# Expert-weight loads and their arrival semaphores in a raw cross-attention plus mixture-of-experts kernel

A Trainium2 kernel in raw Bass, reviewed for correctness before it was run.

## The reference

~~~python
import numpy as np
import jax
import jax.numpy as jnp
def _softmax(x, axis=-1):
    return jax.nn.softmax(x, axis=axis)
def _gelu(x):
    return jax.nn.gelu(x, approximate=True)
def _silu(x):
    return jax.nn.silu(x)
def _sigmoid(x):
    return jax.nn.sigmoid(x)
def _layernorm(x, axis=-1, eps=1e-05):
    m = jnp.mean(x, axis=axis, keepdims=True)
    v = jnp.var(x, axis=axis, keepdims=True)
    return (x - m) / jnp.sqrt(v + eps)
def _scatter_add(tgt, idx, src, axis=0):
    return tgt.at[idx].add(src)
def _segment_sum(src, seg, n):
    return jax.ops.segment_sum(src, seg, n)
kernel_name = 'mk_xattn_ffn_d1_seqx_r8_ed7b4d'
def setup_inputs(seed: int=0):
    np.random.seed(seed)
    _w = jnp.asarray
    def _rec_inputs():
        import jax
        import jax.numpy as jnp
        _rk = jax.random.key(seed)
        x = -0.0002928 + 1 * jax.random.normal(jax.random.fold_in(_rk, 1), (2, 512, 128), jnp.float32)
        _lenS = 512 - jax.random.randint(jax.random.fold_in(_rk, 7), (2,), 0, max(1, 512 // 4) + 1, jnp.int32)
        _lenS2 = 32 - jax.random.randint(jax.random.fold_in(_rk, 8), (2,), 0, max(1, 32 // 4) + 1, jnp.int32)
        _ctx_1024P = jax.random.normal(jax.random.fold_in(_rk, 11), (2, 16, 128), jnp.float32)
        _ctx_1024c = jax.random.dirichlet(jax.random.fold_in(_rk, 511), 0.3 * jnp.ones((16,), jnp.float32), (2, 32))
        _ctx_1024t = jnp.einsum('bsk,bkd->bsd', _ctx_1024c, _ctx_1024P)
        _ctx_1024t = _ctx_1024t * jax.lax.rsqrt(jnp.mean(jnp.square(_ctx_1024t)) + 1e-12) * 0.953939
        ctx_1024 = -1.39393e-06 + 0.999914 * (_ctx_1024t + 0.3 * jax.random.normal(jax.random.fold_in(_rk, 611), (2, 32, 128), jnp.float32))
        return (x, ctx_1024)
    x, ctx_1024 = _rec_inputs()
    def _L0_xattn_setup():
        import jax, jax.numpy as jnp
        import numpy as np
        N_HEADS = 16
        HIDDEN = 128
        HEAD = HIDDEN // N_HEADS
        key = jax.random.key(seed)
        ks = jax.random.split(key, 11)
        B, S, H = (2, 256, HIDDEN)
        s = 1.0 / np.sqrt(H)
        return {'query': jax.random.normal(ks[0], (B, S, H), jnp.float32), 'key': jax.random.normal(ks[1], (B, S, H), jnp.float32), 'value': jax.random.normal(ks[2], (B, S, H), jnp.float32), 'Wq': jax.random.normal(ks[3], (H, H), jnp.float32) * s, 'bq': jnp.zeros((H,), jnp.float32), 'Wk': jax.random.normal(ks[4], (H, H), jnp.float32) * s, 'bk': jnp.zeros((H,), jnp.float32), 'Wv': jax.random.normal(ks[5], (H, H), jnp.float32) * s, 'bv': jnp.zeros((H,), jnp.float32), 'Wo': jax.random.normal(ks[6], (H, H), jnp.float32) * s, 'bo': jnp.zeros((H,), jnp.float32)}
    _L0_xattn_all = _L0_xattn_setup()
    _L0_xattn_in = {k: v for k, v in _L0_xattn_all.items() if k in ('Wq', 'bq', 'Wk', 'bk', 'Wv', 'bv', 'Wo', 'bo')}
    del _L0_xattn_all
    def _L0_ffn_setup():
        import jax, jax.numpy as jnp
        import numpy as np
        H = 128
        I = 64
        E = 32
        TOP_K = 6
        N_GROUP = 8
        TOPK_GROUP = 4
        SCALE = 2.5
        N_SHARED = 2
        SI = I * N_SHARED
        B, S = (2, 128)
        key = jax.random.key(seed)
        ks = jax.random.split(key, 8)
        x = jax.random.normal(ks[0], (B, S, H), jnp.float32)
        gate_weight = jax.random.normal(ks[1], (E, H), jnp.float32) * 0.02
        e_score_correction_bias = jax.random.normal(ks[2], (E,), jnp.float32) * 0.01
        experts_gate_up = jax.random.normal(ks[3], (E, 2 * I, H), jnp.float32) * 0.02
        experts_down = jax.random.normal(ks[4], (E, H, I), jnp.float32) * 0.02
        shared_gate_w = jax.random.normal(ks[5], (SI, H), jnp.float32) * 0.02
        shared_up_w = jax.random.normal(ks[6], (SI, H), jnp.float32) * 0.02
        shared_down_w = jax.random.normal(ks[7], (H, SI), jnp.float32) * 0.02
        return {'x': x, 'gate_weight': gate_weight, 'e_score_correction_bias': e_score_correction_bias, 'experts_gate_up': experts_gate_up, 'experts_down': experts_down, 'shared_gate_w': shared_gate_w, 'shared_up_w': shared_up_w, 'shared_down_w': shared_down_w}
    _L0_ffn_all = _L0_ffn_setup()
    _L0_ffn_in = {k: v for k, v in _L0_ffn_all.items() if k in ('gate_weight', 'e_score_correction_bias', 'experts_gate_up', 'experts_down', 'shared_gate_w', 'shared_up_w', 'shared_down_w')}
    del _L0_ffn_all
    return {'x': x, 'ctx_1024': ctx_1024, 'L0_xattn_Wq': _L0_xattn_in['Wq'], 'L0_xattn_bq': _L0_xattn_in['bq'], 'L0_xattn_Wk': _L0_xattn_in['Wk'], 'L0_xattn_bk': _L0_xattn_in['bk'], 'L0_xattn_Wv': _L0_xattn_in['Wv'], 'L0_xattn_bv': _L0_xattn_in['bv'], 'L0_xattn_Wo': _L0_xattn_in['Wo'], 'L0_xattn_bo': _L0_xattn_in['bo'], 'L0_ffn_gate_weight': _L0_ffn_in['gate_weight'], 'L0_ffn_e_score_correction_bias': _L0_ffn_in['e_score_correction_bias'], 'L0_ffn_experts_gate_up': _L0_ffn_in['experts_gate_up'], 'L0_ffn_experts_down': _L0_ffn_in['experts_down'], 'L0_ffn_shared_gate_w': _L0_ffn_in['shared_gate_w'], 'L0_ffn_shared_up_w': _L0_ffn_in['shared_up_w'], 'L0_ffn_shared_down_w': _L0_ffn_in['shared_down_w']}
def reference(x, ctx_1024, L0_xattn_Wq, L0_xattn_bq, L0_xattn_Wk, L0_xattn_bk, L0_xattn_Wv, L0_xattn_bv, L0_xattn_Wo, L0_xattn_bo, L0_ffn_gate_weight, L0_ffn_e_score_correction_bias, L0_ffn_experts_gate_up, L0_ffn_experts_down, L0_ffn_shared_gate_w, L0_ffn_shared_up_w, L0_ffn_shared_down_w):
    import jax
    import jax.numpy as jnp
    def _L0_xattn_ref(query, key, value, Wq, bq, Wk, bk, Wv, bv, Wo, bo):
        import jax, jax.numpy as jnp
        import numpy as np
        N_HEADS = 16
        HIDDEN = 128
        HEAD = HIDDEN // N_HEADS
        B, Sq, H = query.shape
        Sk = key.shape[1]
        q = (query @ Wq + bq).reshape(B, Sq, N_HEADS, HEAD).transpose(0, 2, 1, 3)
        k = (key @ Wk + bk).reshape(B, Sk, N_HEADS, HEAD).transpose(0, 2, 1, 3)
        v = (value @ Wv + bv).reshape(B, Sk, N_HEADS, HEAD).transpose(0, 2, 1, 3)
        scores = jnp.einsum('bhqd,bhkd->bhqk', q, k) / np.sqrt(HEAD).astype(np.float32)
        attn = jax.nn.softmax(scores, axis=-1)
        out = jnp.einsum('bhqk,bhkd->bhqd', attn, v)
        out = out.transpose(0, 2, 1, 3).reshape(B, Sq, H)
        return out @ Wo + bo
    def _L0_ffn_ref(x, gate_weight, e_score_correction_bias, experts_gate_up, experts_down, shared_gate_w, shared_up_w, shared_down_w):
        import jax, jax.numpy as jnp
        import numpy as np
        H = 128
        I = 64
        E = 32
        TOP_K = 6
        N_GROUP = 8
        TOPK_GROUP = 4
        SCALE = 2.5
        N_SHARED = 2
        SI = I * N_SHARED
        B, S = (2, 128)
        b, s, h = x.shape
        xf = x.reshape(-1, h)
        T = xf.shape[0]
        logits = xf.astype(jnp.float32) @ gate_weight.astype(jnp.float32).T
        scores = jax.nn.sigmoid(logits)
        sfc = scores + e_score_correction_bias[None, :]
        gs = E // N_GROUP
        group_scores = sfc.reshape(T, N_GROUP, gs).max(axis=-1)
        _, gidx = jax.lax.top_k(group_scores, TOPK_GROUP)
        gmask = jnp.zeros((T, N_GROUP), bool).at[jnp.arange(T)[:, None], gidx].set(True)
        smask = jnp.repeat(gmask, gs, axis=1)
        masked = jnp.where(smask, sfc, 0.0)
        _, topk_idx = jax.lax.top_k(masked, TOP_K)
        tw = jnp.take_along_axis(scores, topk_idx, axis=1)
        tw = tw / (tw.sum(-1, keepdims=True) + 1e-20)
        tw = (tw * SCALE).astype(xf.dtype)
        combine = jnp.zeros((T, E), xf.dtype).at[jnp.arange(T)[:, None], topk_idx].add(tw)
        def expert_step(acc, inp):
            gu, dn, c = inp
            g = xf @ gu[:I].T
            u = xf @ gu[I:].T
            o = jax.nn.silu(g) * u @ dn.T
            return (acc + c[:, None] * o, None)
        routed, _ = jax.lax.scan(expert_step, jnp.zeros_like(xf), (experts_gate_up, experts_down, combine.T))
        sh = jax.nn.silu(xf @ shared_gate_w.T) * (xf @ shared_up_w.T)
        shared_out = sh @ shared_down_w.T
        return (routed + shared_out).reshape(b, s, h)
    x = x + _L0_xattn_ref(_layernorm(x, axis=-1), ctx_1024, ctx_1024, L0_xattn_Wq, L0_xattn_bq, L0_xattn_Wk, L0_xattn_bk, L0_xattn_Wv, L0_xattn_bv, L0_xattn_Wo, L0_xattn_bo)
    x = x + _L0_ffn_ref(_layernorm(x, axis=-1), L0_ffn_gate_weight, L0_ffn_e_score_correction_bias, L0_ffn_experts_gate_up, L0_ffn_experts_down, L0_ffn_shared_gate_w, L0_ffn_shared_up_w, L0_ffn_shared_down_w)
    return x
_drawn_inputs = setup_inputs
def setup_inputs(seed=0):
    import zlib
    import numpy as np
    out = dict(_drawn_inputs(seed))
    spreads = {'L0_xattn_bq': (0.0, 0.299),
     'L0_xattn_bk': (0.0, 0.8),
     'L0_xattn_bv': (0.0, 0.1),
     'L0_xattn_bo': (0.0, 0.1)}
    factors = {'L0_ffn_gate_weight': 8.0,
     'L0_ffn_e_score_correction_bias': 8.0,
     'L0_ffn_experts_gate_up': 8.0,
     'L0_ffn_experts_down': 8.0,
     'L0_ffn_shared_gate_w': 8.0,
     'L0_ffn_shared_up_w': 8.0,
     'L0_ffn_shared_down_w': 8.0}
    for name, (base, spread) in spreads.items():
        noise = np.random.default_rng([zlib.crc32(name.encode()), seed]).standard_normal(out[name].shape)
        drawn = base * np.exp(spread * noise) if base else spread * noise
        out[name] = jnp.asarray(drawn.astype(out[name].dtype))
    for name, factor in factors.items():
        out[name] = (out[name] * factor).astype(out[name].dtype)
    return out
~~~

## The kernel before

This version failed with a semaphore race:

~~~text
SemaphoreRace: DVE (I-512) waits for semaphore $103 w_in >= 16, which can be met by SP (I-54) (incremented it to 16) and also by SP (I-57) (incremented it to 64): on hardware the wait may pass after either.
~~~

~~~python
from contextlib import ExitStack
import concourse.bass as bass
from concourse import mybir
F32 = mybir.dt.float32
F32R = mybir.dt.float32r
BF16 = mybir.dt.bfloat16
ALU = mybir.AluOpType
ACT = mybir.ActivationFunctionType
AXIS_X = mybir.AxisListType.X
P = 128
B = 2
SEQ = 512
TPB = SEQ // P
T = B * SEQ
HEADS, HD, KEYS = 16, 8, 32
HPG = P // KEYS
HG = HEADS // HPG
VE_W = HPG * HD + HPG
EXPERTS, GROUPS, TOP_GROUPS, TOP_K = 32, 8, 4, 6
EPG = EXPERTS // GROUPS
ROUTE_SCALE = 2.5
INTER = 64
PAIRS = EXPERTS // 2
W_GU, W_D = 2 * P, P
W_PAIR = W_GU + W_D
LOOPS = (PAIRS - 2) // 2
PARTS = 3
EPS = 1e-5
SENTINEL = -3.0e38
TAKEN = 3.0e38
SMALL = [("ctx4T", B * P), ("wk", P), ("wv", P), ("wq", P), ("wo", P), ("bq", 1), ("bk", 1),
         ("bv", P), ("bo", P), ("gate", EXPERTS), ("ebias", EXPERTS)]
def columns(names):
    at, where = 0, {}
    for name, n in names:
        where[name] = (at, at + n)
        at += n
    return where, at
SMALL_AT, SMALL_W = columns(SMALL)
def xattn_moe(nc, x_tok, small_in, weights_in, out_t):
    ctx = ExitStack()
    with ctx:
        def sb(name, shape, dt=F32):
            return ctx.enter_context(nc.sbuf_tensor(name, shape, dt))
        def sem(name):
            return ctx.enter_context(nc.semaphore(name))
        x = sb("x", [P, T])
        small = sb("small", [P, SMALL_W])
        raw_w = sb("raw_w", [P, (PAIRS + 1) * W_PAIR])
        def part(name):
            return small[:, SMALL_AT[name][0]:SMALL_AT[name][1]]
        ident = sb("ident", [P, P])
        ident_bf = sb("ident_bf", [P, P], BF16)
        head_of_row = sb("head_of_row", [P, HEADS])
        local_head = sb("local_head", [P, HPG, HD])
        neg_pick = sb("neg_pick", [HEADS, HG, P])
        neg_pick_r = sb("neg_pick_r", [HEADS, HG, P], F32R)
        pick = sb("pick", [PARTS * EXPERTS, PAIRS * P], BF16)
        k_t = sb("k_t", [P, B * KEYS])
        k_hi = sb("k_hi", [P, B * KEYS], F32R)
        k_lo = sb("k_lo", [P, B * KEYS])
        kblk_hi = sb("kblk_hi", [P, B, HEADS, KEYS], F32R)
        kblk_lo = sb("kblk_lo", [P, B, HEADS, KEYS], F32R)
        v_rep = sb("v_rep", [P, B, P])
        v_ext = sb("v_ext", [P, B, HG, VE_W])
        wq_hi = sb("wq_hi", [P, P], F32R)
        wq_lo = sb("wq_lo", [P, P], F32R)
        stats = sb("stats", [P, B * TPB, 6])
        mv = sb("mv", [P, B * TPB, 2])
        var_e = sb("var_e", [P, B * TPB])
        rs_a = sb("rs_a", [P, B * TPB])
        rs_b = sb("rs_b", [P, B * TPB])
        rs_c = sb("rs_c", [P, B * TPB])
        rstd = sb("rstd", [P, B * TPB])
        xn = sb("xn", [P, T])
        xb = sb("xb", [P, T])
        xn_hi = sb("xn_hi", [P, T], F32R)
        xn_lo = sb("xn_lo", [P, T], F32R)
        q_hi = sb("q_hi", [P, T], F32R)
        q_lo = sb("q_lo", [P, T], F32R)
        smax = sb("smax", [P, B * TPB, HEADS])
        smax_t = sb("smax_t", [HEADS, T], F32R)
        probs = sb("probs", [P, B, HG, SEQ])
        rden = sb("rden", [P, B * TPB, HG, HPG])
        att = sb("att", [P, T])
        att_t = sb("att_t", [P, T])
        y = sb("y", [P, T])
        stats2 = sb("stats2", [P, B * TPB, 6])
        mv2 = sb("mv2", [P, B * TPB, 2])
        rstd2 = sb("rstd2", [P, B * TPB])
        yn = sb("yn", [P, T])
        yn_hi = sb("yn_hi", [P, T], F32R)
        yn_lo = sb("yn_lo", [P, T], F32R)
        gate_hi = sb("gate_hi", [P, EXPERTS], F32R)
        gate_lo = sb("gate_lo", [P, EXPERTS], F32R)
        exp_l = sb("exp_l", [P, B, TPB, EXPERTS])
        exp_1 = sb("exp_1", [P, B, TPB, EXPERTS])
        score = sb("score", [P, B, TPB, EXPERTS])
        sfc = sb("sfc", [P, B, TPB, EXPERTS])
        g_pad = GROUPS + TOP_GROUPS
        e_pad = EXPERTS + 8 - TOP_K
        g_max = sb("g_max", [P, B, TPB, g_pad])
        g_top = sb("g_top", [P, B, TPB, 8])
        g_mark = sb("g_mark", [P, B, TPB, g_pad])
        g_sel = sb("g_sel", [P, B, TPB, GROUPS])
        masked = sb("masked", [P, B, TPB, e_pad])
        e_top = sb("e_top", [P, B, TPB, 8])
        e_mark = sb("e_mark", [P, B, TPB, e_pad])
        chosen = sb("chosen", [P, B, TPB, EXPERTS])
        ch_sum = sb("ch_sum", [P, B, TPB])
        ch_sc = sb("ch_sc", [P, B, TPB])
        ch_rec = sb("ch_rec", [P, B, TPB])
        comb = sb("comb", [P, B, TPB, EXPERTS])
        comb_r1 = sb("comb_r1", [P, B, TPB, EXPERTS])
        comb_r2 = sb("comb_r2", [P, B, TPB, EXPERTS])
        comb3 = sb("comb3", [P, B, TPB, PARTS, EXPERTS], BF16)
        comb_t = sb("comb_t", [PARTS * EXPERTS, T], BF16)
        w_hi = [sb(f"w_hi{s}", [P, W_PAIR], F32R) for s in range(2)]
        w_lo = [sb(f"w_lo{s}", [P, W_PAIR], F32R) for s in range(2)]
        act_g = [sb(f"act_g{b}", [P, SEQ]) for b in range(B)]
        gu = [sb(f"gu{b}", [P, SEQ]) for b in range(B)]
        h = [sb(f"h{b}", [P, SEQ]) for b in range(B)]
        h_hi = [sb(f"h_hi{b}", [P, SEQ], F32R) for b in range(B)]
        h_lo = [sb(f"h_lo{b}", [P, SEQ], F32R) for b in range(B)]
        result = sb("result", [P, T])
        bank = [ctx.enter_context(nc.psum_tensor(f"bank{i}", [P, SEQ], F32)) for i in range(8)]
        kv_ps = bank[6]
        x_in = [sem(f"x_in{b}") for b in range(B)]
        small_in_s = sem("small_in")
        w_in = sem("w_in")
        out_done = sem("out_done")
        consts = sem("consts")
        pool_step = sem("pool_step")
        kblk_ready = sem("kblk_ready")
        vext_ready = sem("vext_ready")
        h_lo_ready = sem("h_lo_ready")
        act_step = sem("act_step")
        ln_exp = sem("ln_exp")
        xn_hi_ready = sem("xn_hi_ready")
        q_hi_ready = sem("q_hi_ready")
        probs_ready = sem("probs_ready")
        att_t_ready = sem("att_t_ready")
        yn_hi_ready = sem("yn_hi_ready")
        exp_l_ready = sem("exp_l_ready")
        comb_t_ready = sem("comb_t_ready")
        silu_ready = sem("silu_ready")
        h_hi_ready = sem("h_hi_ready")
        gu_hi_ready = sem("gu_hi_ready")
        d_hi_ready = sem("d_hi_ready")
        vec_step = sem("vec_step")
        kv_read = sem("kv_read")
        small_hi_ready = sem("small_hi_ready")
        var_ready = sem("var_ready")
        xn_ready = sem("xn_ready")
        xn_lo_ready = sem("xn_lo_ready")
        q_lo_ready = sem("q_lo_ready")
        smax_ready = sem("smax_ready")
        smax_t_ready = sem("smax_t_ready")
        att_ready = sem("att_ready")
        y_ready = sem("y_ready")
        yn_ready = sem("yn_ready")
        yn_lo_ready = sem("yn_lo_ready")
        comb3_ready = sem("comb3_ready")
        gu_ready = sem("gu_ready")
        h_ready = sem("h_ready")
        gu_lo_ready = sem("gu_lo_ready")
        d_lo_ready = sem("d_lo_ready")
        result_ready = sem("result_ready")
        kv_done = sem("kv_done")
        xn_t_done = sem("xn_t_done")
        q_done = sem("q_done")
        score_done = sem("score_done")
        smax_t_done = sem("smax_t_done")
        score_t_done = sem("score_t_done")
        av_done = sem("av_done")
        att_t_done = sem("att_t_done")
        proj_done = sem("proj_done")
        yn_t_done = sem("yn_t_done")
        logits_done = sem("logits_done")
        comb_t_done = sem("comb_t_done")
        gate_done = sem("gate_done")
        up_done = sem("up_done")
        spread_done = sem("spread_done")
        down_done = sem("down_done")
        def tile_of(tensor, b, t, w=P):
            i = b * TPB + t
            return tensor[:, i * w:(i + 1) * w]
        def row(tensor, b):
            return tensor[:, b * SEQ:(b + 1) * SEQ]
        block = ctx.enter_context(nc.Block())
        @block.sync
        def _(sp):
            for b in range(B):
                sp.dma_start(row(x, b), x_tok[:, b * SEQ:(b + 1) * SEQ]).then_inc(x_in[b], 16)
            cuts = [0, 3, 8, 13, PAIRS + 1]
            for lo, hi in zip(cuts, cuts[1:]):
                sp.dma_start(raw_w[:, lo * W_PAIR:hi * W_PAIR],
                             weights_in[:, lo * W_PAIR:hi * W_PAIR]).then_inc(w_in, 16)
            for b in range(B):
                sp.wait_ge(result_ready, b + 1)
                sp.dma_start(out_t[:, b * SEQ:(b + 1) * SEQ], row(result, b)).then_inc(out_done, 16)
            sp.wait_ge(out_done, 16 * B)
        @block.gpsimd
        def _(pool):
            steps = [0]
            def step(ins):
                steps[0] += 1
                ins.then_inc(pool_step, 1)
                pool.wait_ge(pool_step, steps[0])
            step(nc.gpsimd.memset(ident[:], 0.0))
            nc.gpsimd.affine_select(out=ident[:], in_=ident[:], compare_op=ALU.not_equal, fill=1.0, base=0,
                                    pattern=[[-1, P]], channel_multiplier=1).then_inc(consts, 1)
            step(nc.gpsimd.memset(head_of_row[:], 1.0))
            step(nc.gpsimd.affine_select(out=head_of_row[:], in_=head_of_row[:], compare_op=ALU.is_ge, fill=0.0,
                                         base=0, pattern=[[-HD, HEADS]], channel_multiplier=1))
            step(nc.gpsimd.affine_select(out=head_of_row[:], in_=head_of_row[:], compare_op=ALU.is_ge, fill=0.0,
                                         base=HD - 1, pattern=[[HD, HEADS]], channel_multiplier=-1))
            step(nc.gpsimd.memset(local_head[:], 1.0))
            step(nc.gpsimd.affine_select(out=local_head[:], in_=local_head[:], compare_op=ALU.is_ge, fill=0.0,
                                         base=0, pattern=[[-KEYS, HPG], [0, HD]], channel_multiplier=1))
            step(nc.gpsimd.affine_select(out=local_head[:], in_=local_head[:], compare_op=ALU.is_ge, fill=0.0,
                                         base=KEYS - 1, pattern=[[KEYS, HPG], [0, HD]], channel_multiplier=-1))
            pool.wait_ge(kv_read, 1)
            for b in range(B):
                for part_k, blk in ((k_hi[:].bitcast(F32), kblk_hi), (k_lo[:], kblk_lo)):
                    keys = part_k[:, b * KEYS:(b + 1) * KEYS].unsqueeze(1).broadcast_to([P, HEADS, KEYS])
                    heads = head_of_row[:].unsqueeze(2).broadcast_to([P, HEADS, KEYS])
                    nc.gpsimd.tensor_tensor(blk[:, b], keys, heads, ALU.mult).then_inc(kblk_ready, 1)
            pool.wait_ge(kv_read, 2)
            for b in range(B):
                mask = local_head[:].rearrange("p h d -> p (h d)").unsqueeze(1).broadcast_to([P, HG, HPG * HD])
                nc.gpsimd.tensor_tensor(v_ext[:, b, :, 0:HPG * HD],
                                        v_rep[:, b].rearrange("p (g c) -> p g c", g=HG), mask,
                                        ALU.mult).then_inc(vext_ready, 1)
                for g in range(HG):
                    nc.gpsimd.tensor_copy(v_ext[:, b, g, HPG * HD:VE_W],
                                          local_head[:, :, 0]).then_inc(vext_ready, 1)
            step(nc.gpsimd.memset(neg_pick[:], -1.0))
            step(nc.gpsimd.affine_select(out=neg_pick[:], in_=neg_pick[:].rearrange("p g (h k) -> p g h k", h=HPG),
                                         compare_op=ALU.is_equal, fill=0.0, base=0,
                                         pattern=[[-HPG, HG], [-1, HPG], [0, KEYS]], channel_multiplier=1))
            nc.gpsimd.tensor_copy(neg_pick_r[:], neg_pick[:]).then_inc(consts, 1)
            for b in range(B):
                pool.wait_ge(small_in_s, 16)
                pool.wait_ge(x_in[b], 16)
                nc.gpsimd.tensor_tensor(row(xb, b).rearrange("p (t f) -> p t f", t=TPB),
                                        row(x, b).rearrange("p (t f) -> p t f", t=TPB),
                                        part("bo").unsqueeze(1).broadcast_to([P, TPB, P]),
                                        ALU.add).then_inc(consts, 1)
            nc.gpsimd.tensor_copy(ident_bf[:], ident[:]).then_inc(consts, 1)
            step(nc.gpsimd.memset(pick[:], 0.0))
            for k in range(PARTS):
                step(nc.gpsimd.affine_select(out=pick[:], in_=pick[:], compare_op=ALU.not_equal, fill=1.0,
                                             base=-k * EXPERTS, pattern=[[-2, PAIRS], [-1, 2], [0, INTER]],
                                             channel_multiplier=1))
            step(nc.gpsimd.memset(g_max[:], SENTINEL))
            nc.gpsimd.memset(masked[:], SENTINEL).then_inc(consts, 1)
            def low_part(pair, b):
                pool.wait_ge(h_hi_ready, 2 * pair + b + 1)
                nc.gpsimd.tensor_tensor(h_lo[b][:], h[b][:], h_hi[b][:].bitcast(F32),
                                        ALU.subtract).then_inc(h_lo_ready, 1)
            low_part(0, 0)
            low_part(0, 1)
            with pool.Fori(0, PAIRS // 2) as it:
                for s in range(2):
                    for b in range(B):
                        low_part(it * 2 + (1 + s), b)
        @block.scalar
        def _(act):
            act.dma_start(small[:], small_in[:, :]).then_inc(small_in_s, 16)
            steps = [0]
            def step(ins):
                steps[0] += 1
                ins.then_inc(act_step, 1)
                act.wait_ge(act_step, steps[0])
            def inverse_root(n, b):
                v = slice(b * TPB, (b + 1) * TPB)
                act.wait_ge(var_ready, n)
                step(nc.scalar.activation(rs_b[:, v], var_e[:, v], ACT.Ln))
                nc.scalar.activation(rs_a[:, v], rs_b[:, v], ACT.Exp, scale=-0.5).then_inc(ln_exp, 1)
            for b in range(B):
                inverse_root(b + 1, b)
            for b in range(B):
                act.wait_ge(xn_t_done, b + 1)
                nc.scalar.activation(row(xn_hi, b), bank[b][:], ACT.Copy).then_inc(xn_hi_ready, 1)
            for b in range(B):
                act.wait_ge(q_done, b + 1)
                nc.scalar.activation(row(q_hi, b), bank[2 + b][:], ACT.Identity,
                                     bias=part("bq")).then_inc(q_hi_ready, 1)
            for b in range(B):
                for g in range(HG):
                    act.wait_ge(score_t_done, b * HG + g + 1)
                    nc.scalar.activation(probs[:, b, g], bank[4 + g][:], ACT.Exp).then_inc(probs_ready, 1)
            for b in range(B):
                act.wait_ge(att_t_done, b + 1)
                nc.scalar.activation(row(att_t, b), bank[2 + b][:], ACT.Copy).then_inc(att_t_ready, 1)
                inverse_root(B + b + 1, b)
            for b in range(B):
                act.wait_ge(yn_t_done, b + 1)
                nc.scalar.activation(row(yn_hi, b), bank[2 + b][:], ACT.Copy).then_inc(yn_hi_ready, 1)
                act.wait_ge(logits_done, b + 1)
                nc.scalar.activation(exp_l[:, b].rearrange("p t e -> p (t e)"), bank[6 + b][:, 0:TPB * EXPERTS],
                                     ACT.Exp, scale=-1.0).then_inc(exp_l_ready, 1)
            def silu(pair, b, first=False):
                act.wait_ge(gate_done, 2 * pair + b + 1)
                if not first:
                    act.wait_ge(gu_ready, 2 * pair + b - 1)
                nc.scalar.activation(act_g[b][:], bank[2 + b][:], ACT.Silu).then_inc(silu_ready, 1)
            def high_part(pair, b, first=False):
                act.wait_ge(h_ready, 2 * pair + b + 1)
                if not first:
                    act.wait_ge(down_done, 2 * pair + b - 1)
                nc.scalar.activation(h_hi[b][:], h[b][:], ACT.Copy).then_inc(h_hi_ready, 1)
            def weights_high(pair, slot, at, n, ready):
                nc.scalar.activation(w_hi[slot][:, at:at + n], raw_w[:, bass.ds(pair * W_PAIR + at, n)],
                                     ACT.Copy).then_inc(ready, 1)
            act.wait_ge(w_in, 16)
            weights_high(0, 0, 0, W_GU, gu_hi_ready)
            weights_high(0, 0, W_GU, W_D, d_hi_ready)
            weights_high(1, 1, 0, W_GU, gu_hi_ready)
            silu(0, 0, first=True)
            silu(0, 1, first=True)
            high_part(0, 0, first=True)
            for b in range(B):
                act.wait_ge(comb_t_done, b + 1)
                nc.scalar.activation(row(comb_t, b), bank[6 + b][:].bitcast(BF16)[0:PARTS * EXPERTS, SEQ:2 * SEQ],
                                     ACT.Copy).then_inc(comb_t_ready, 1)
            act.wait_ge(w_in, 16 * 4)
            def pair_steps(pair, slot, last=False):
                if not last:
                    act.wait_ge(up_done, 2 * pair)
                    weights_high(pair + 1, 1 - slot, 0, W_GU, gu_hi_ready)
                silu(pair, 0)
                act.wait_ge(h_ready, 2 * pair)
                nc.scalar.activation(h_hi[1][:], h[1][:], ACT.Copy).then_inc(h_hi_ready, 1)
                silu(pair, 1)
                weights_high(pair, slot, W_GU, W_D, d_hi_ready)
                high_part(pair, 0)
            with act.Fori(0, LOOPS) as it:
                for s in range(2):
                    pair_steps(it * 2 + (1 + s), 1 - s)
            pair_steps(PAIRS - 1, 1)
            pair_steps(PAIRS, 0, last=True)
            high_part(PAIRS, 1)
            act.wait_ge(down_done, 2 * PAIRS + 1)
            nc.scalar.activation(row(result, 0), bank[0][:], ACT.Copy).then_inc(result_ready, 1)
        @block.vector
        def _(dve):
            steps = [0]
            def mark(ins):
                steps[0] += 1
                ins.then_inc(vec_step, 1)
            def settle():
                dve.wait_ge(vec_step, steps[0])
            def step(ins):
                mark(ins)
                settle()
            def moments(src, st, out, b):
                for t in range(TPB):
                    mark(nc.vector.bn_stats(st[:, b * TPB + t], tile_of(src, b, t)))
                settle()
                for t in range(TPB):
                    mark(nc.vector.bn_aggr(out[:, b * TPB + t], st[:, b * TPB + t]))
                settle()
                v = slice(b * TPB, (b + 1) * TPB)
                nc.vector.tensor_scalar(var_e[:, v], out[:, v, 1], EPS, None, ALU.add).then_inc(var_ready, 1)
            def normalise(src, m, r, out, b, n, ready):
                v = slice(b * TPB, (b + 1) * TPB)
                dve.wait_ge(ln_exp, n)
                step(nc.vector.tensor_tensor(rs_b[:, v], rs_a[:, v], rs_a[:, v], ALU.mult))
                step(nc.vector.scalar_tensor_tensor(rs_c[:, v], rs_b[:, v], -0.5, var_e[:, v], ALU.mult, ALU.mult))
                step(nc.vector.scalar_tensor_tensor(r[:, v], rs_c[:, v], 1.5, rs_a[:, v], ALU.add, ALU.mult))
                for t in range(TPB):
                    i = b * TPB + t
                    nc.vector.tensor_scalar(tile_of(out, b, t), tile_of(src, b, t), m[:, i, 0:1], r[:, i:i + 1],
                                            ALU.subtract, ALU.mult).then_inc(ready, 1)
            for b in range(B):
                dve.wait_ge(x_in[b], 16)
                moments(x, stats, mv, b)
                if b == 0:
                    dve.wait_ge(small_in_s, 16)
                    mark(nc.vector.tensor_copy(wq_hi[:], part("wq")))
                    mark(nc.vector.tensor_copy(gate_hi[:], part("gate")))
                    settle()
                    nc.vector.tensor_tensor(wq_lo[:], part("wq"), wq_hi[:].bitcast(F32),
                                            ALU.subtract).then_inc(small_hi_ready, 1)
                    nc.vector.tensor_tensor(gate_lo[:], part("gate"), gate_hi[:].bitcast(F32),
                                            ALU.subtract).then_inc(small_hi_ready, 1)
                    dve.wait_ge(kv_done, 1)
                    step(nc.vector.tensor_scalar(k_t[:], kv_ps[:, 0:B * KEYS], part("bk"), HD ** -0.5,
                                                 ALU.add, ALU.mult))
                    step(nc.vector.tensor_copy(k_hi[:], k_t[:]))
                    nc.vector.tensor_tensor(k_lo[:], k_t[:], k_hi[:].bitcast(F32), ALU.subtract).then_inc(kv_read, 1)
                    nc.vector.tensor_tensor(v_rep[:], kv_ps[:, P:P + B * P].rearrange("p (b f) -> p b f", b=B),
                                            part("bv").unsqueeze(1).broadcast_to([P, B, P]),
                                            ALU.add).then_inc(kv_read, 1)
                normalise(x, mv, rstd, xn, b, b + 1, xn_ready)
            for b in range(B):
                dve.wait_ge(xn_hi_ready, b + 1)
                nc.vector.tensor_tensor(row(xn_lo, b), bank[b][:], row(xn_hi, b).bitcast(F32),
                                        ALU.subtract).then_inc(xn_lo_ready, 1)
            for b in range(B):
                dve.wait_ge(q_hi_ready, b + 1)
                nc.vector.scalar_tensor_tensor(row(q_lo, b), bank[2 + b][:], part("bq"), row(q_hi, b).bitcast(F32),
                                               ALU.add, ALU.subtract).then_inc(q_lo_ready, 1)
            for b in range(B):
                for t in range(TPB):
                    i = b * TPB + t
                    dve.wait_ge(score_done, i + 1)
                    nc.vector.tensor_reduce(out=smax[:, i], in_=bank[4 + t][:].rearrange("p (h k) -> p h k", k=KEYS),
                                            op=ALU.max, axis=AXIS_X).then_inc(smax_ready, 1)
                dve.wait_ge(smax_t_done, b + 1)
                nc.vector.tensor_copy(row(smax_t, b), bank[b][0:HEADS, :]).then_inc(smax_t_ready, 1)
            for b in range(B):
                for half, where in ((0, bank[2 + b]), (1, bank[b])):
                    i = b * TPB + 2 * half
                    dve.wait_ge(av_done, b * 2 + half + 1)
                    sums = where[:, 0:2 * HG * VE_W].rearrange("p (g c) -> p g c", c=VE_W)
                    dens = rden[:, i:i + 2].rearrange("p t g h -> p (t g) h")
                    step(nc.vector.reciprocal(dens, sums[:, :, HPG * HD:VE_W]))
                    nc.vector.tensor_tensor(
                        att[:, i * P:(i + 2) * P].rearrange("p (g h d) -> p g h d", h=HPG, d=HD),
                        sums[:, :, 0:HPG * HD].rearrange("p g (h d) -> p g h d", d=HD),
                        dens.unsqueeze(3).broadcast_to([P, 2 * HG, HPG, HD]), ALU.mult).then_inc(att_ready, 1)
            for b in range(B):
                dve.wait_ge(proj_done, b + 1)
                dve.wait_ge(consts, 4)
                nc.vector.tensor_tensor(row(y, b), bank[b][:], row(xb, b), ALU.add).then_inc(y_ready, 1)
                dve.wait_ge(y_ready, b + 1)
                moments(y, stats2, mv2, b)
                normalise(y, mv2, rstd2, yn, b, B + b + 1, yn_ready)
            def low_yn(b):
                dve.wait_ge(yn_hi_ready, b + 1)
                nc.vector.tensor_tensor(row(yn_lo, b), bank[2 + b][:], row(yn_hi, b).bitcast(F32),
                                        ALU.subtract).then_inc(yn_lo_ready, 1)
            def route(b):
                flat = "p t e -> p (t e)"
                dve.wait_ge(exp_l_ready, b + 1)
                step(nc.vector.tensor_scalar(exp_1[:, b], exp_l[:, b], 1.0, None, ALU.add))
                step(nc.vector.reciprocal(score[:, b], exp_1[:, b]))
                step(nc.vector.tensor_tensor(sfc[:, b], score[:, b],
                                             part("ebias").unsqueeze(1).broadcast_to([P, TPB, EXPERTS]), ALU.add))
                step(nc.vector.tensor_reduce(out=g_max[:, b, :, 0:GROUPS],
                                             in_=sfc[:, b].rearrange("p t (g e) -> p t g e", e=EPG),
                                             op=ALU.max, axis=AXIS_X))
                for t in range(TPB):
                    mark(nc.vector.max(g_top[:, b, t], g_max[:, b, t, 0:GROUPS]))
                settle()
                step(nc.vector.memset(g_top[:, b, :, TOP_GROUPS:8], SENTINEL))
                for t in range(TPB):
                    mark(nc.vector.match_replace(out=g_mark[:, b, t], in_to_replace=g_top[:, b, t],
                                                 in_values=g_max[:, b, t], imm_value=TAKEN))
                settle()
                step(nc.vector.tensor_scalar(g_sel[:, b], g_mark[:, b, :, 0:GROUPS], TAKEN, None, ALU.is_equal))
                step(nc.vector.tensor_tensor(
                    masked[:, b, :, 0:EXPERTS].rearrange("p t (g e) -> p t g e", e=EPG),
                    sfc[:, b].rearrange("p t (g e) -> p t g e", e=EPG),
                    g_sel[:, b].unsqueeze(3).broadcast_to([P, TPB, GROUPS, EPG]), ALU.mult))
                for t in range(TPB):
                    mark(nc.vector.max(e_top[:, b, t], masked[:, b, t, 0:EXPERTS]))
                settle()
                step(nc.vector.memset(e_top[:, b, :, TOP_K:8], SENTINEL))
                for t in range(TPB):
                    mark(nc.vector.match_replace(out=e_mark[:, b, t], in_to_replace=e_top[:, b, t],
                                                 in_values=masked[:, b, t], imm_value=TAKEN))
                settle()
                step(nc.vector.scalar_tensor_tensor(chosen[:, b], e_mark[:, b, :, 0:EXPERTS], TAKEN, score[:, b],
                                                    ALU.is_equal, ALU.mult))
                step(nc.vector.tensor_reduce(out=ch_sum[:, b], in_=chosen[:, b], op=ALU.add, axis=AXIS_X))
                step(nc.vector.tensor_scalar(ch_sc[:, b], ch_sum[:, b], 1e-20, 1.0 / ROUTE_SCALE, ALU.add, ALU.mult))
                step(nc.vector.reciprocal(ch_rec[:, b], ch_sc[:, b]))
                step(nc.vector.tensor_tensor(comb[:, b], chosen[:, b],
                                             ch_rec[:, b].unsqueeze(2).broadcast_to([P, TPB, EXPERTS]), ALU.mult))
                step(nc.vector.tensor_copy(comb3[:, b, :, 0], comb[:, b]))
                step(nc.vector.tensor_tensor(comb_r1[:, b], comb[:, b], comb3[:, b, :, 0], ALU.subtract))
                step(nc.vector.tensor_copy(comb3[:, b, :, 1], comb_r1[:, b]))
                step(nc.vector.tensor_tensor(comb_r2[:, b], comb_r1[:, b], comb3[:, b, :, 1], ALU.subtract))
                nc.vector.tensor_copy(comb3[:, b, :, 2], comb_r2[:, b]).then_inc(comb3_ready, 1)
            def weights_low(pair, slot, at, n, ready, hi_ready):
                dve.wait_ge(hi_ready, pair + 1)
                nc.vector.tensor_tensor(w_lo[slot][:, at:at + n], raw_w[:, bass.ds(pair * W_PAIR + at, n)],
                                        w_hi[slot][:, at:at + n].bitcast(F32), ALU.subtract).then_inc(ready, 1)
            def gated(pair, b, first=False):
                dve.wait_ge(silu_ready, 2 * pair + b + 1)
                dve.wait_ge(up_done, 2 * pair + b + 1)
                if not first:
                    dve.wait_ge(h_ready, 2 * pair + b - 1)
                nc.vector.tensor_tensor(gu[b][:], bank[4 + b][:], act_g[b][:], ALU.mult).then_inc(gu_ready, 1)
            def weighted(pair, b):
                dve.wait_ge(spread_done, 2 * pair + b - 1)
                dve.wait_ge(gu_ready, 2 * pair + b + 1)
                dve.wait_ge(h_lo_ready, 2 * pair + b - 1)
                nc.vector.tensor_tensor(h[b][:], bank[6 + b][:], gu[b][:], ALU.mult).then_inc(h_ready, 1)
            low_yn(0)
            low_yn(1)
            dve.wait_ge(w_in, 16)
            weights_low(0, 0, 0, W_GU, gu_lo_ready, gu_hi_ready)
            weights_low(0, 0, W_GU, W_D, d_lo_ready, d_hi_ready)
            weights_low(1, 1, 0, W_GU, gu_lo_ready, gu_hi_ready)
            dve.wait_ge(consts, 6)
            for b in range(B):
                route(b)
            for b in range(B):
                gated(0, b, first=True)
                dve.wait_ge(gu_ready, b + 1)
                nc.vector.tensor_copy(h[b][:], gu[b][:]).then_inc(h_ready, 1)
            dve.wait_ge(w_in, 16 * 4)
            def pair_steps(pair, slot, last=False):
                if not last:
                    weights_low(pair + 1, 1 - slot, 0, W_GU, gu_lo_ready, gu_hi_ready)
                gated(pair, 0)
                weighted(pair, 0)
                gated(pair, 1)
                weights_low(pair, slot, W_GU, W_D, d_lo_ready, d_hi_ready)
                weighted(pair, 1)
            with dve.Fori(0, LOOPS) as it:
                for s in range(2):
                    pair_steps(it * 2 + (1 + s), 1 - s)
            pair_steps(PAIRS - 1, 1)
            pair_steps(PAIRS, 0, last=True)
            dve.wait_ge(down_done, 2 * PAIRS + 2)
            nc.vector.tensor_copy(row(result, 1), bank[1][:]).then_inc(result_ready, 1)
        @block.tensor
        def _(pe):
            def wide(out, pairs, start=True, stop=True):
                for n, (lhs_t, rhs) in enumerate(pairs):
                    last = nc.tensor.matmul(out, lhs_t, rhs, start=start and n == 0,
                                            stop=stop and n == len(pairs) - 1)
                return last
            pe.wait_ge(small_in_s, 16)
            ctx_t = part("ctx4T").rearrange("p (b r k) -> p b r k", b=B, r=HPG)
            nc.tensor.matmul(kv_ps[:, 0:B * KEYS], part("wk"), ctx_t[:, :, 0, :], start=True, stop=True)
            for b in range(B):
                last = nc.tensor.matmul(kv_ps[:, P + b * P:P + (b + 1) * P], part("ctx4T")[:, b * P:(b + 1) * P],
                                        part("wv"), start=True, stop=True)
            last.then_inc(kv_done, 1)
            for b in range(B):
                for t in range(TPB):
                    pe.wait_ge(xn_ready, b * TPB + t + 1)
                    if b == 0 and t == 0:
                        pe.wait_ge(consts, 1)
                    last = nc.tensor.transpose(bank[b][:, t * P:(t + 1) * P], tile_of(xn, b, t), ident[:])
                last.then_inc(xn_t_done, 1)
            pe.wait_ge(small_hi_ready, 1)
            for b in range(B):
                pe.wait_ge(xn_hi_ready, b + 1)
                pe.wait_ge(xn_lo_ready, b + 1)
                wide(bank[2 + b][:], [(wq_hi[:], row(xn_hi, b)), (wq_hi[:], row(xn_lo, b)),
                                      (wq_lo[:], row(xn_hi, b))]).then_inc(q_done, 1)
            pe.wait_ge(kblk_ready, 4)
            pe.wait_ge(consts, 2)
            for b in range(B):
                for t in range(TPB):
                    if b == 0:
                        pe.wait_ge(q_hi_ready, 1)
                    else:
                        pe.wait_ge(q_hi_ready, 2)
                        pe.wait_ge(probs_ready, (b - 1) * HG + t + 1)
                    nc.tensor.matmul(bank[4 + t][:], tile_of(q_hi, b, t),
                                     kblk_hi[:, b].rearrange("p h k -> p (h k)"),
                                     start=True, stop=True).then_inc(score_done, 1)
                for t in range(TPB):
                    i = b * TPB + t
                    pe.wait_ge(smax_ready, i + 1)
                    if t == 0:
                        pe.wait_ge(xn_lo_ready, b + 1)
                    last = nc.tensor.transpose(bank[b][0:HEADS, t * P:(t + 1) * P], smax[:, i], ident[:])
                last.then_inc(smax_t_done, 1)
                pe.wait_ge(q_lo_ready, b + 1)
                pe.wait_ge(smax_t_ready, b + 1)
                for g in range(HG):
                    hs = slice(g * HPG, (g + 1) * HPG)
                    k_h = kblk_hi[:, b, hs].rearrange("p h k -> p (h k)")
                    k_l = kblk_lo[:, b, hs].rearrange("p h k -> p (h k)")
                    wide(bank[4 + g][:], [(k_h, row(q_hi, b)), (k_h, row(q_lo, b)), (k_l, row(q_hi, b)),
                                          (neg_pick_r[:, g], row(smax_t, b))]).then_inc(score_t_done, 1)
            pe.wait_ge(vext_ready, B * (1 + HG))
            for b in range(B):
                for half, where in ((0, bank[2 + b]), (1, bank[b])):
                    for t2 in range(2):
                        t = 2 * half + t2
                        for g in range(HG):
                            pe.wait_ge(probs_ready, b * HG + g + 1)
                            at = (t2 * HG + g) * VE_W
                            last = nc.tensor.matmul(where[:, at:at + VE_W], probs[:, b, g, t * P:(t + 1) * P],
                                                    v_ext[:, b, g], start=True, stop=True)
                    last.then_inc(av_done, 1)
            for b in range(B):
                pe.wait_ge(att_ready, 2 * b + 2)
                for t in range(TPB):
                    last = nc.tensor.transpose(bank[2 + b][:, t * P:(t + 1) * P], tile_of(att, b, t), ident[:])
                last.then_inc(att_t_done, 1)
            for b in range(B):
                pe.wait_ge(att_t_ready, b + 1)
                for t in range(TPB):
                    last = nc.tensor.matmul(bank[b][:, t * P:(t + 1) * P], tile_of(att_t, b, t), part("wo"),
                                            start=True, stop=True)
                last.then_inc(proj_done, 1)
            for b in range(B):
                for t in range(TPB):
                    pe.wait_ge(yn_ready, b * TPB + t + 1)
                    last = nc.tensor.transpose(bank[2 + b][:, t * P:(t + 1) * P], tile_of(yn, b, t), ident[:])
                last.then_inc(yn_t_done, 1)
            pe.wait_ge(small_hi_ready, 2)
            for b in range(B):
                pe.wait_ge(yn_hi_ready, b + 1)
                pe.wait_ge(yn_lo_ready, b + 1)
                for t in range(TPB):
                    out = bank[6 + b][:, t * EXPERTS:(t + 1) * EXPERTS]
                    last = wide(out, [(tile_of(yn_hi, b, t), gate_hi[:]), (tile_of(yn_hi, b, t), gate_lo[:]),
                                      (tile_of(yn_lo, b, t), gate_hi[:])])
                last.then_inc(logits_done, 1)
            def gate_up(pair, b, slot):
                g, u = slice(0, P), slice(P, W_GU)
                for where, w, done in ((bank[2 + b], g, gate_done), (bank[4 + b], u, up_done)):
                    if done is gate_done:
                        waits = silu_ready
                    else:
                        waits = gu_ready
                    if not (isinstance(pair, int) and pair == 0):
                        pe.wait_ge(waits, 2 * pair + b - 1)
                    wide(where[:], [(w_hi[slot][:, w], row(yn_hi, b)), (w_hi[slot][:, w], row(yn_lo, b)),
                                    (w_lo[slot][:, w], row(yn_hi, b))]).then_inc(done, 1)
            def spread(pair, b):
                pe.wait_ge(h_ready, 2 * pair + b - 1)
                nc.tensor.matmul(bank[6 + b][:], pick[:, bass.ds((pair - 1) * P, P)], row(comb_t, b),
                                 start=True, stop=True).then_inc(spread_done, 1)
            def down(pair, b, slot, start=False, stop=False):
                pe.wait_ge(h_lo_ready, 2 * pair + b + 1)
                w = slice(W_GU, W_PAIR)
                wide(bank[b][:], [(w_hi[slot][:, w], h_hi[b][:]), (w_hi[slot][:, w], h_lo[b][:]),
                                  (w_lo[slot][:, w], h_hi[b][:])], start=start, stop=stop).then_inc(down_done, 1)
            pe.wait_ge(gu_lo_ready, 1)
            for b in range(B):
                gate_up(0, b, 0)
            for b in range(B):
                pe.wait_ge(comb3_ready, b + 1)
                if b == 0:
                    pe.wait_ge(consts, 5)
                for t in range(TPB):
                    last = nc.tensor.transpose(
                        bank[6 + b][:].bitcast(BF16)[0:PARTS * EXPERTS, SEQ + t * P:SEQ + (t + 1) * P],
                        comb3[:, b, t].rearrange("p k e -> p (k e)"), ident_bf[:])
                last.then_inc(comb_t_done, 1)
            def pair_steps(pair, slot, first=False):
                pe.wait_ge(gu_lo_ready, pair + 1)
                for b in range(B):
                    gate_up(pair, b, slot)
                    if first:
                        pe.wait_ge(comb_t_ready, b + 1)
                    spread(pair, b)
                    if b == 0:
                        pe.wait_ge(d_lo_ready, pair)
                    down(pair - 1, b, 1 - slot, start=first)
                    if first:
                        for t in range(TPB):
                            nc.tensor.matmul(bank[b][:, t * P:(t + 1) * P], tile_of(y, b, t), ident[:],
                                             start=False, stop=False)
            pe.wait_ge(consts, 6)
            pair_steps(1, 1, first=True)
            pair_steps(2, 0)
            with pe.Fori(1, LOOPS) as it:
                for s in range(2):
                    pair_steps(it * 2 + (1 + s), 1 - s)
            pair_steps(PAIRS - 1, 1)
            pair_steps(PAIRS, 0)
            pe.wait_ge(d_lo_ready, PAIRS + 1)
            for b in range(B):
                down(PAIRS, b, 0, stop=True)
def kernel(**inputs):
    import numpy as _np
    import concourse.bacc as _bacc
    from concourse import mybir as _mybir
    from concourse.bass_utils import run_bass_kernel_spmd as _run
    a = {k.removeprefix("L0_"): _np.asarray(v) for k, v in inputs.items()}
    x_tok = a["x"].reshape(B * TPB, P, P).transpose(1, 0, 2).reshape(P, T)
    ctx_t = a["ctx_1024"].transpose(2, 0, 1)
    over = lambda v: _np.broadcast_to(v[None, :], (P, v.shape[0]))
    small = {
        "ctx4T": _np.broadcast_to(ctx_t[:, :, None, :], (P, B, HPG, KEYS)).reshape(P, B * P),
        "wk": a["xattn_Wk"], "wv": a["xattn_Wv"], "wq": a["xattn_Wq"], "wo": a["xattn_Wo"],
        "bq": a["xattn_bq"][:, None], "bk": a["xattn_bk"][:, None],
        "bv": over(a["xattn_bv"]), "bo": over(a["xattn_bo"]),
        "gate": a["ffn_gate_weight"].T, "ebias": over(a["ffn_e_score_correction_bias"]),
    }
    gu = a["ffn_experts_gate_up"].reshape(PAIRS, 2, 2, INTER, P).transpose(4, 0, 2, 1, 3).reshape(P, PAIRS, W_GU)
    down = a["ffn_experts_down"].transpose(0, 2, 1).reshape(PAIRS, P, P).transpose(1, 0, 2)
    shared = _np.concatenate([a["ffn_shared_gate_w"].T, a["ffn_shared_up_w"].T, a["ffn_shared_down_w"].T], axis=1)
    weights = _np.concatenate([shared, _np.concatenate([gu, down], axis=2).reshape(P, PAIRS * W_PAIR)], axis=1)
    arrays = {
        "x_tok": x_tok,
        "small": _np.concatenate([small[name] for name, _ in SMALL], axis=1),
        "weights": weights,
    }
    arrays = {k: _np.ascontiguousarray(v) for k, v in arrays.items()}
    nc = _bacc.Bacc("TRN2", target_bir_lowering=False, num_devices=1)
    aps = [nc.dram_tensor(f"{k}_dram", v.shape, _mybir.dt.from_np(v.dtype), kind="ExternalInput").ap()
           for k, v in arrays.items()]
    out_t = nc.dram_tensor("out_t_dram", (P, T), _mybir.dt.float32, kind="ExternalOutput").ap()
    xattn_moe(nc, *aps, out_t)
    r = _run(nc, [{f"{k}_dram": v for k, v in arrays.items()}], core_ids=[0])
    return r.results[0]["out_t_dram"].T.reshape(B, SEQ, P)
~~~

## The change

The weights arrive in four DMA pieces, and a consumer must know that the piece it reads has landed. The change replaces the one shared counter with one semaphore per piece, all cut from the module-level list `W_CUTS`. ScalarE and VectorE wait for the first piece before the shared expert and the first routed pair. They wait for the other three pieces before the main pair loop, so the late pieces still load under the attention phase.

~~~diff
--- before.py
+++ after.py
@@ -24,8 +24,9 @@
 W_GU, W_D = 2 * P, P
 W_PAIR = W_GU + W_D
 LOOPS = (PAIRS - 2) // 2
 PARTS = 3
+W_CUTS = [0, 3, 8, 13, PAIRS + 1]
 EPS = 1e-5
 SENTINEL = -3.0e38
 TAKEN = 3.0e38
 SMALL = [("ctx4T", B * P), ("wk", P), ("wv", P), ("wq", P), ("wo", P), ("bq", 1), ("bk", 1),
@@ -126,9 +127,9 @@
         bank = [ctx.enter_context(nc.psum_tensor(f"bank{i}", [P, SEQ], F32)) for i in range(8)]
         kv_ps = bank[6]
         x_in = [sem(f"x_in{b}") for b in range(B)]
         small_in_s = sem("small_in")
-        w_in = sem("w_in")
+        w_in = [sem(f"w_in{n}") for n in range(len(W_CUTS) - 1)]
         out_done = sem("out_done")
         consts = sem("consts")
         pool_step = sem("pool_step")
         kblk_ready = sem("kblk_ready")
@@ -191,12 +192,11 @@
         @block.sync
         def _(sp):
             for b in range(B):
                 sp.dma_start(row(x, b), x_tok[:, b * SEQ:(b + 1) * SEQ]).then_inc(x_in[b], 16)
-            cuts = [0, 3, 8, 13, PAIRS + 1]
-            for lo, hi in zip(cuts, cuts[1:]):
+            for n, (lo, hi) in enumerate(zip(W_CUTS, W_CUTS[1:])):
                 sp.dma_start(raw_w[:, lo * W_PAIR:hi * W_PAIR],
-                             weights_in[:, lo * W_PAIR:hi * W_PAIR]).then_inc(w_in, 16)
+                             weights_in[:, lo * W_PAIR:hi * W_PAIR]).then_inc(w_in[n], 16)
             for b in range(B):
                 sp.wait_ge(result_ready, b + 1)
                 sp.dma_start(out_t[:, b * SEQ:(b + 1) * SEQ], row(result, b)).then_inc(out_done, 16)
             sp.wait_ge(out_done, 16 * B)
@@ -313,9 +313,9 @@
                 nc.scalar.activation(h_hi[b][:], h[b][:], ACT.Copy).then_inc(h_hi_ready, 1)
             def weights_high(pair, slot, at, n, ready):
                 nc.scalar.activation(w_hi[slot][:, at:at + n], raw_w[:, bass.ds(pair * W_PAIR + at, n)],
                                      ACT.Copy).then_inc(ready, 1)
-            act.wait_ge(w_in, 16)
+            act.wait_ge(w_in[0], 16)
             weights_high(0, 0, 0, W_GU, gu_hi_ready)
             weights_high(0, 0, W_GU, W_D, d_hi_ready)
             weights_high(1, 1, 0, W_GU, gu_hi_ready)
             silu(0, 0, first=True)
@@ -324,9 +324,10 @@
             for b in range(B):
                 act.wait_ge(comb_t_done, b + 1)
                 nc.scalar.activation(row(comb_t, b), bank[6 + b][:].bitcast(BF16)[0:PARTS * EXPERTS, SEQ:2 * SEQ],
                                      ACT.Copy).then_inc(comb_t_ready, 1)
-            act.wait_ge(w_in, 16 * 4)
+            for arrived in w_in[1:]:
+                act.wait_ge(arrived, 16)
             def pair_steps(pair, slot, last=False):
                 if not last:
                     act.wait_ge(up_done, 2 * pair)
                     weights_high(pair + 1, 1 - slot, 0, W_GU, gu_hi_ready)
@@ -492,9 +493,9 @@
                 dve.wait_ge(h_lo_ready, 2 * pair + b - 1)
                 nc.vector.tensor_tensor(h[b][:], bank[6 + b][:], gu[b][:], ALU.mult).then_inc(h_ready, 1)
             low_yn(0)
             low_yn(1)
-            dve.wait_ge(w_in, 16)
+            dve.wait_ge(w_in[0], 16)
             weights_low(0, 0, 0, W_GU, gu_lo_ready, gu_hi_ready)
             weights_low(0, 0, W_GU, W_D, d_lo_ready, d_hi_ready)
             weights_low(1, 1, 0, W_GU, gu_lo_ready, gu_hi_ready)
             dve.wait_ge(consts, 6)
@@ -503,9 +504,10 @@
             for b in range(B):
                 gated(0, b, first=True)
                 dve.wait_ge(gu_ready, b + 1)
                 nc.vector.tensor_copy(h[b][:], gu[b][:]).then_inc(h_ready, 1)
-            dve.wait_ge(w_in, 16 * 4)
+            for arrived in w_in[1:]:
+                dve.wait_ge(arrived, 16)
             def pair_steps(pair, slot, last=False):
                 if not last:
                     weights_low(pair + 1, 1 - slot, 0, W_GU, gu_lo_ready, gu_hi_ready)
                 gated(pair, 0)
~~~

## The check

The check is the build for the chip, then a run in the instruction-level simulator with its race detector on. The run must end, and the outputs must be finite and agree with the reference within bounds. The ways it can end:

A. it passes
B. a data race: two accesses to the same memory (SBUF, PSUM or DRAM) that nothing orders, a PSUM bank conflict among them
C. a semaphore race: a wait that different increments can meet, or an increment or clear that is not ordered with a wait and can change what the wait sees
D. deadlock or hang: instructions wait on each other for ever, whether the build finds the cycle, the simulator stops, or the run times out
E. NaN or inf turns up in an output or on the way
F. wrong values: finite, but they differ from the reference by more than the check allows
G. a read of memory that was never written or still holds another tile's data, or an access out of bounds
H. the build refuses the kernel: no space, an operand or instruction that the hardware rules do not allow, or a check of the builder such as low-precision accumulation
I. the chip stops the program with an error

## The review, before the run

**Weight loads (the changed area).** Each `w_in[n]` receives one `then_inc(w_in[n], 16)`, so `wait_ge(w_in[0], 16)` can be met only by the DMA of pairs 0 to 2. The Trainium skill's DMA page gives the reason for this form: a DMA's 16 counts come from engines that finish independently, so DMAs in flight together should not share a semaphore. Before the loop only pairs 0 and 1 are read. Both engines wait on `w_in[1:]` before pairs 3 to 16. No use of the old scalar `w_in` remains, and three more semaphores bring the total to about 60. Safe.

**Weight slots.** `weights_high(pair + 1, 1 - slot, …)` follows `up_done >= 2*pair`, which is the last gate/up of pair-1 on that slot. The down columns are rewritten after `silu(pair, 1)`, whose `gate_done >= 2*pair+2` lies behind `down(pair-2, 1)` in PE order. The `w_lo` writes inherit both orders through `gu_hi_ready` and `d_hi_ready`. Safe.

**h, h_hi, h_lo.**
- `weighted` waits `h_lo_ready >= 2*pair+b-1`, so both GpSimd and ScalarE have finished with the old `h[b]`.
- The `h_hi[1]` copy has no `down_done` wait. It follows `silu(pair, 0)`, and `gate_done >= 2*pair+1` implies `down(pair-2, 1)` finished.
- `h_lo[b]` inherits the same order through `h_hi_ready`. Safe.

**PSUM.** Banks 2/3 are released by `silu_ready`, banks 4/5 by `gu_ready` and banks 6/7 by `h_ready`. Each wait is `2*pair+b-1`, the index of the previous pair. Banks 0/1 open with one `start=first` matmul over all 512 columns, and the residual matmuls accumulate with `start=False`. At the end ScalarE reads bank 0 while PE may still write bank 1, which is a different bank.

**Counts.**
- GpSimd makes 2 + 8·4 = 34 low parts.
- ScalarE makes 1 + 16·2 + 1 = 34 high parts.
- `down_done` reaches 34.
- `gu_hi_ready` and `d_hi_ready` reach 17.
- PE covers pairs 1, 2, 3 to 14, 15 and 16.
- Tracing pairs 0 to 2 and pair 16 finds no cycle of waits.

**Values.** The padded `match_replace` uses four sentinels against four pads, and two against two. `pick`, the gate/up and down layouts and the 2.5 scale agree with the reference. The three-term hi/lo products protect the top-k choice. `g_max` and `masked` pads are filled before `consts >= 6`.

**Semaphores fed by more than one producer.** Most semaphores are incremented by a single engine, so their counts name one event. `out_done` has two DMAs, but its only wait is for the full 32. The exception is `result_ready`:
- ScalarE, after `act.wait_ge(down_done, 2 * PAIRS + 1)` (33), copies bank 0 to `row(result, 0)` with `then_inc(result_ready, 1)`.
- VectorE, after `dve.wait_ge(down_done, 2 * PAIRS + 2)` (34), copies bank 1 to `row(result, 1)` with `then_inc(result_ready, 1)`.
- SP runs `sp.wait_ge(result_ready, b + 1)` and then stores `row(result, b)`.

At b = 0 the wait is `>= 1`, and either increment makes it 1. The thresholds 33 and 34 order the starts only against PE. Nothing orders ScalarE's completion before VectorE's: ScalarE could be delayed while PE finishes `down(16, 1)` and VectorE copies row 1. SP would then store row 0 of `result` before it is written.

In ordinary timing ScalarE is first, because `down(16, 1)` still needs its high part, its GpSimd low part and three matmuls. A detector that works from ordering rather than from observed times must still reject the wait. This is the same class of fault as the reported `w_in` one: a threshold that unordered increments can meet. The earlier run stopped at VectorE's first weight wait, well before this code, so it gave no evidence about it. The wait at b = 1 needs both increments and is sound.

The place that deserves the least trust is the `result_ready` handshake. The main route to a pass is a detector that does not compare a later increment with a wait already satisfied.

Chances: A 0.15, B 0.03, C 0.74, D 0.02, E 0.01, F 0.03, G 0.01, H 0.005, I 0.005.

Forecast: C.

## The result

The version failed with a semaphore race.

~~~text
SemaphoreRace: DVE (I-784) increments semaphore 144:result_ready from 1 to 2 and is not ordered after SP (I-59)'s wait for it >= 1, which can be met by Activation (I-351) (incremented it to 1) and also by this update: on hardware the wait may pass after either.
~~~

## The repair

A later version passed the same check. Against the failing version:

~~~diff
--- before.py
+++ after.py
@@ -166,7 +166,7 @@
         h_ready = sem("h_ready")
         gu_lo_ready = sem("gu_lo_ready")
         d_lo_ready = sem("d_lo_ready")
-        result_ready = sem("result_ready")
+        result_ready = [sem(f"result_ready{b}") for b in range(B)]
         kv_done = sem("kv_done")
         xn_t_done = sem("xn_t_done")
         q_done = sem("q_done")
@@ -197,7 +197,7 @@
                 sp.dma_start(raw_w[:, lo * W_PAIR:hi * W_PAIR],
                              weights_in[:, lo * W_PAIR:hi * W_PAIR]).then_inc(w_in[n], 16)
             for b in range(B):
-                sp.wait_ge(result_ready, b + 1)
+                sp.wait_ge(result_ready[b], 1)
                 sp.dma_start(out_t[:, b * SEQ:(b + 1) * SEQ], row(result, b)).then_inc(out_done, 16)
             sp.wait_ge(out_done, 16 * B)
         @block.gpsimd
@@ -344,7 +344,7 @@
             pair_steps(PAIRS, 0, last=True)
             high_part(PAIRS, 1)
             act.wait_ge(down_done, 2 * PAIRS + 1)
-            nc.scalar.activation(row(result, 0), bank[0][:], ACT.Copy).then_inc(result_ready, 1)
+            nc.scalar.activation(row(result, 0), bank[0][:], ACT.Copy).then_inc(result_ready[0], 1)
         @block.vector
         def _(dve):
             steps = [0]
@@ -521,7 +521,7 @@
             pair_steps(PAIRS - 1, 1)
             pair_steps(PAIRS, 0, last=True)
             dve.wait_ge(down_done, 2 * PAIRS + 2)
-            nc.vector.tensor_copy(row(result, 1), bank[1][:]).then_inc(result_ready, 1)
+            nc.vector.tensor_copy(row(result, 1), bank[1][:]).then_inc(result_ready[1], 1)
         @block.tensor
         def _(pe):
             def wide(out, pairs, start=True, stop=True):
~~~

## Why

**The fault.** One counter, `result_ready`, carries two separate announcements from two engines. ScalarE ends with `nc.scalar.activation(row(result, 0), bank[0][:], ACT.Copy).then_inc(result_ready, 1)`. VectorE ends with `nc.vector.tensor_copy(row(result, 1), bank[1][:]).then_inc(result_ready, 1)`. SP reads the counter with `sp.wait_ge(result_ready, b + 1)` and then stores `row(result, b)`.

At b = 0 the wait is for 1, and it is meant to say that row 0 is written. Both increments add 1 to a counter that starts at 0, so whichever comes first brings it to 1. The value says that one row is finished, but not which one.

**Whether anything fixes the order.** `down_done` reaches 34: 32 increments come from the `pair_steps` calls for pairs 1 to 16 and two from the final `down` calls. ScalarE waits for `2 * PAIRS + 1`, which is 33, and VectorE for `2 * PAIRS + 2`, which is 34. These waits place each copy after the matmuls it reads. They do not place VectorE's copy after the completion of ScalarE's copy.

The other link is that `down(PAIRS, 1)` needs ScalarE's `high_part(PAIRS, 1)`, through the low part on GpSimd. That ScalarE instruction precedes the row 0 copy in the program, so its completion says nothing about the copy. After that wait SP signals nothing that VectorE waits for either, so VectorE's increment is not held until SP has passed it.

**The message.** In the simulated run ScalarE (`Activation (I-351)`) took the counter to 1, and VectorE (`DVE (I-784)`) took it from 1 to 2. The detector asked whether that second increment was ordered after `SP (I-59)`'s wait for 1. It was not, so the wait "can be met by Activation (I-351) (incremented it to 1) and also by this update". The order seen in the run was the harmless one; the report concerns an order that the program allows.

**The repair.** The declaration becomes `[sem(f"result_ready{b}") for b in range(B)]`. ScalarE increments `result_ready[0]`, VectorE increments `result_ready[1]`, and SP waits with `sp.wait_ge(result_ready[b], 1)`. All four edited lines belong to the cure and none is unrelated.

Each semaphore now has one increment, so a wait for 1 can be met only by the copy whose row is then stored. This cures the fault: it removes the possibility of an early store of row 0 as well as the report. It also lets row 1's semaphore rise first without harm, since SP still waits for row 0 before storing it.

**The earlier change.** Splitting `w_in` was sound and is not the cause here. This run no longer reports `w_in`, and the version that passed keeps the four `w_in` semaphores. It also keeps `out_done`, which two stores share, because the only wait on it asks for the full `16 * B`.

**What stays open.** No run shows row 0 stored early or wrong output values. An alternative that keeps one counter, such as a VectorE wait for `result_ready >= 1` before its copy, was not run. It would put the increments in order, but it would not order VectorE's increment after SP's wait, so the detector's answer to it is unknown.

## On a chip

It could do harm on a chip: if ScalarE's row 0 copy were delayed past VectorE's row 1 copy, SP would store row 0 of `result` before it was fully written. This rests on the code, on the tool's words "on hardware the wait may pass after either", and on the Trainium skill's page "Trainium Architecture — The Big Picture", which says engines run in parallel and synchronise only through semaphores. In ordinary timing the harmless order is likely, because VectorE must also wait for the matmuls of `down(PAIRS, 1)`, and no run above shows the bad one.

## The review in hindsight

The review was right in both letter and place. The deciding step was to look beyond the changed lines and sort the semaphores by how many producers feed them, which left `result_ready` as the exception. It then worked the b = 0 wait with numbers: "At b = 0 the wait is `>= 1`, and either increment makes it 1."

It also separated the observed order from the guaranteed one: "The thresholds 33 and 34 order the starts only against PE." The message reports exactly this: ScalarE's increment came first in the run, and VectorE's was still rejected. The reservation it kept, that a detector might not compare a later increment with a wait already satisfied, is settled by the result.

Noting that the earlier run stopped before this code was sound too, since it kept the absence of an earlier report on `result_ready` from counting as evidence. Its reading of the `w_in` change and of `out_done` agrees with the passing version.

## What to carry to other kernels

When a semaphore race is repaired on one counter, check every other semaphore for the same shape, because the first report can hide a later one. List the producers of each semaphore: where two engines or two DMAs increment one counter and nothing orders their increments, a wait below the full total does not say which of them has finished. Give each announcement its own semaphore, or wait only for the full total. Waits on a third engine's progress set the earliest point at which each of two copies may start; they do not by themselves order when the copies finish.
